# A change to a kernel

A Trainium2 kernel in raw Bass. Each change is traced through the code before it is run; then its result is given, and at the end why.

## The inputs

From the reference program:

~~~python
kernel_name = 'mk_prb_d1_jaxref_r2_6b548a'
_drawn_inputs = setup_inputs
def setup_inputs(seed: int=0):
    np.random.seed(seed)
    _w = jnp.asarray
    def _L0_attn_setup():
        import jax, jax.numpy as jnp
        import numpy as np
        N, B, C = (144, 64, 512)
        H = 16
        P_PER_TASK = 4
        NUM_TASKS = 7
        def _prompt_mask(n, p, num_tasks, dtype):
            P = (num_tasks + 1) * p
            r = jnp.arange(n)[:, None]
            c = jnp.arange(n)[None, :]
            blocked = (c < P) & ~((r < P) & (r >= c // p * p))
            return jnp.where(blocked, -jnp.inf, 0.0).astype(dtype)
        key = jax.random.key(seed)
        k1, k2, k3 = jax.random.split(key, 3)
        x = jax.random.normal(k1, (N, B, C), dtype=jnp.float32)
        Wqkv = jax.random.normal(k2, (3 * C, C), dtype=jnp.float32) * 0.02
        bqkv = jnp.zeros((3 * C,), dtype=jnp.float32)
        Wproj = jax.random.normal(k3, (C, C), dtype=jnp.float32) * 0.02
        bproj = jnp.zeros((C,), dtype=jnp.float32)
        return {'x': x, 'Wqkv': Wqkv, 'bqkv': bqkv, 'Wproj': Wproj, 'bproj': bproj}
    _L0_attn_in = _L0_attn_setup()
    def _L0_ffn_setup():
        import jax, jax.numpy as jnp
        import numpy as np
        FP8_MAX = 448.0
        SCALE = 1.0
        _FP8_DTYPE = getattr(jnp, 'float8_e4m3fn', jnp.float16)
        def quantize_e4m3(t, scale):
            return jnp.clip(t / scale, -FP8_MAX, FP8_MAX).astype(_FP8_DTYPE)
        key = jax.random.key(seed)
        kx, kw = jax.random.split(key)
        B, N, C, F = (8, 2048, 512, 512)
        x = jax.random.normal(kx, (B, N, C), dtype=jnp.float32)
        weight = jax.random.normal(kw, (F, C), dtype=jnp.float32) * 0.02
        bias = jnp.zeros((F,), dtype=jnp.float32)
        return {'x': x, 'weight': weight, 'bias': bias}
    _L0_ffn_in = _L0_ffn_setup()
    _d = {'L0_attn_x': _L0_attn_in['x'], 'L0_attn_Wqkv': _L0_attn_in['Wqkv'], 'L0_attn_bqkv': _L0_attn_in['bqkv'], 'L0_attn_Wproj': _L0_attn_in['Wproj'], 'L0_attn_bproj': _L0_attn_in['bproj'], 'L0_ffn_weight': _L0_ffn_in['weight'], 'L0_ffn_bias': _L0_ffn_in['bias']}
    _x0 = _d['L0_attn_x']
    _d['L0_attn_x'] = jax.random.normal(jax.random.fold_in(jax.random.key(seed), 1), (8, 2048, 512), dtype=_x0.dtype)
    del _x0
    return _d
def setup_inputs(seed=0):
    import zlib
    import numpy as np
    out = dict(_drawn_inputs(seed))
    spreads = {'L0_attn_bqkv': (0.0, 0.1), 'L0_attn_bproj': (0.0, 0.1), 'L0_ffn_bias': (0.0, 0.1)}
    factors = {}
    for name, (base, spread) in spreads.items():
        noise = np.random.default_rng([zlib.crc32(name.encode()), seed]).standard_normal(out[name].shape)
        drawn = base * np.exp(spread * noise) if base else spread * noise
        out[name] = jnp.asarray(drawn.astype(out[name].dtype))
    for name, factor in factors.items():
        out[name] = (out[name] * factor).astype(out[name].dtype)
    return out
~~~

## The kernel

This version passes the check below. Parts that the changes do not touch are left out, as marked.

~~~python
from contextlib import ExitStack
import concourse.bass as bass
from concourse import mybir
F32 = mybir.dt.float32
F16 = mybir.dt.float16
BF16 = mybir.dt.bfloat16
FP8 = mybir.dt.float8e4
I32 = mybir.dt.int32
ALU = mybir.AluOpType
ACT = mybir.ActivationFunctionType
AX_X = mybir.AxisListType.X
AX_XY = mybir.AxisListType.XY
P = 128
N = 8
B = 2048
C = 512
H = 16
D = C // H
KC = C // P
QKV = 3 * C
EPS = 1e-5
PROMPT = 4
TILES = N * B // P
PAIR = 2 * N
QUAD = 4 * C
# ... lines 26 to 33 stand in the diff
    return UNITS * g + r + max(0, r - 4)
def keys_of(n):
    return PROMPT if n % N < PROMPT else N
def key_units(n):
    return [(units_before(n) + q, 4 * q) for q in range(1 if n % N < PROMPT else 2)]
def heavy_count(i, n):
    return i * N + (n // N) * 4 + max(0, n % N - 3)
def last_unit(n):
    return units_before(n + 1) - 1
def tile_count(i, n):
    return i * PAIR + (n + 1)
def ring_count(i, n, size):
    return i * (PAIR // size) + n // size + 1
def unit_count(i, u):
    return i * (2 * UNITS) + (u + 1)
# ... lines 49 to 61 stand in the diff
    return IN_TURN.index(t)
def tile(i, n):
    return i * PAIR + n
def summed_turn(t):
    return SUMMED.index(t) + 1
def live(i, j, lag):
    return not isinstance(i, int) or 0 <= i * PAIR + j - lag < TILES
def at(i, j, first_slot):
    return isinstance(i, int) and (i, j) == (0, first_slot)
def run_slots(eng, slot):
    for j in range(PAIR):
        slot(0, j)
    for i in range(1, TILES // PAIR):
        for j in range(PAIR):
            slot(i, j)
    for j in range(ENDING - TILES):
        slot(TILES // PAIR, j)
def attention_and_fp8_linear(nc, x, Wqkv, bqkv, Wproj, bproj, Wffn, bffn, out):
# ... lines 80 to 82 left out
    with ExitStack() as ctx:
# ... lines 84 to 114 left out
        stats = sb("stats", [P, 6], F32)
        mean_var = sb("mean_var", [P, 2, 2], F32)
# ... lines 117 to 128 left out
        q_first = sb("q_first", [P, C], F32)
# ... lines 130 to 142 left out
        q_ps = tuple(bank(f"q_ps{k}") for k in range(4))
# ... lines 144 to 205 left out
        mean_var_ready = sem("mean_var_ready")
# ... lines 207 to 214 left out
        q_summed, k_summed, v_summed, lin_summed = (
            sem(n) for n in ("q_summed", "k_summed", "v_summed", "lin_summed"))
        k_kept, v_kept, lin_rounded = (sem(n) for n in ("k_kept", "v_kept", "lin_rounded"))
        qk_multiplied = sem("qk_multiplied")
        q_copied = sem("q_copied")
        first_key_multiplied = sem("first_key_multiplied")
        qk_reduced = sem("qk_reduced")
# ... lines 222 to 239 left out
        def late_bank(t):
            return {0: proj_ps, 1: q_ps[0], 2: q_ps[1], 3: q_ps[2]}[(late_turn(t) - 1) % 4] if t >= FIRST_LATE else proj_ps
# ... lines 242 to 249 left out
        def late_products_place(t, q):
            if t >= TILES - 2:
                at = (0, 2 * N * C)[TILES - 1 - t] + q * QUAD
                return kv[:, at:at + QUAD]
            return prod_pv[:, (units_before(t) + q) % PRODS, :]
        def second_p(t):
            at = 4 * H * SHARED.index(t)
            return q_ps[3][:, at:at + 4 * H].rearrange("p (h m) -> p h m", m=4)
        minus_ident = x16[:, 0, 0:P]
        banks = (lin_ps, proj_ps, k_ps, v_ps, *q_ps)
        KEYS, VALUES, QUERIES, PROJ = range(4)
        w_loaded = (wk_loaded, wv_loaded, wq_loaded, wproj_loaded)
        PART_BANKS = (lin_ps, proj_ps, v_ps, q_ps[0], q_ps[1], q_ps[2], lin_ps, proj_ps,
                      q_ps[0], q_ps[1], q_ps[2], lin_ps, lin_ps, proj_ps, lin_ps, proj_ps)
        PART_AFTER = {6: 0, 7: 1, 8: 3, 9: 4, 10: 5, 11: 6, 12: 11, 13: 7, 14: 12, 15: 13}
        SCALE_OF = (0, 0, 1, 2)
        TOP_BANKS = (q_ps[3], q_ps[3], lin_ps)
# ... lines 267 to 281 left out
        def _(sp):
# ... lines 283 to 295 left out
            def slot(i, j):
                if live(i, j, 0) and i * PAIR + j >= 4:
                    n = j
                    after(sp, x_lo_ready, tile_count(i, n - 4))
                    load_x(i, n)
                if live(i, j, L_RES):
                    n = j - L_RES
                    after(sp, y_stored[n % 4], 16 * (ring_count(i, n, 4) - 1))
                    sp.dma_start(xs[:, n % 4, :],
                                 x_v[n % N, i + n // PAIR, (n // N) % 2]).then_inc(res_loaded[n % 4], 16)
                if at(i, j, L_SPLIT):
                    sp.wait_ge(v_bias_projected, 1)
                if live(i, j, L_SPLIT):
                    n = j - L_SPLIT
                    after(sp, o_lo_ready, tile_count(i, n))
                    sp.sem_inc(o_split_seen, 1)
# ... lines 312 to 331 stand in the diff
                    sp.dma_start(bo_all, bproj.partition_broadcast(P)).then_inc(out_biases_loaded, 16)
# ... lines 333 to 343 stand in the diff
                                               wffn_16[:, o * C:(o + 1) * C]).then_inc(wffn_transposed, 16)
                if live(i, j, L_PROJ):
                    n = j - L_PROJ
                    after(sp, y_added[n % 2], 16 * ring_count(i, n, 2))
                    sp.dma_start(out_v[n % N, i + n // PAIR, (n // N) % 2],
                                 xs[:, n % 4, :]).then_inc(y_stored[n % 4], 16)
            def ending():
                sp.wait_ge(x_lo_ready, TILES)
                for t in range(LATE_XS, TILES):
                    sp.dma_start(xn[:, t % 4, :], x_v[t % N, t // PAIR, (t // N) % 2]).then_inc(x_loaded[t % 4], 16)
                def load_residual(t):
                    sp.wait_ge(y_stored[t % 4], 16 * (ring_count(0, t, 4) - 1))
                    sp.dma_start(xs[:, t % 4, :], x_v[t % N, t // PAIR, (t // N) % 2]).then_inc(res_loaded[t % 4], 16)
                def store(t):
                    if t >= FIRST_LATE:
                        sp.wait_ge(late_y_ready, late_turn(t))
# ... lines 360 to 384 left out
        def _(pool):
# ... lines 386 to 419 left out
            def probabilities(i, n, keys):
# ... lines 421 to 425 left out
                after(pool, last_key_multiplied, min(heavy_count(i, n - 2), heavy_count(0, TILES - N - 1)))
# ... lines 427 to 429 left out
            def shift(i, n):
                keys = keys_of(n)
# ... lines 432 to 440 left out
            def first_key(i, n):
                after(pool, q_copied, heavy_count(i, n))
# ... lines 443 to 445 left out
                nc.gpsimd.tensor_tensor(prod_qk[:, row, :], q_first[:, :], k_all[:, (n // N) % 2, key, :],
                                        ALU.mult).then_inc(first_key_multiplied, 1)
            def add_residual(i, n):
                after(pool, proj_scaled, tile_count(i, n))
                if tile(i, n) < BIASED:
                    after(pool, bias_added[n // 2 % 2], 16 * ring_count(i, n, 4))
                else:
                    pool.wait_ge(res_loaded[n % 4], 16 * ring_count(i, n, 4))
                nc.gpsimd.dma_start(xs[:, n % 4, :], projected[:, n % 2, :],
                                    accum_op=ALU.add).then_inc(y_added[n % 2], 16)
            def add_bias(i, n):
                for t in (n, n + 1):
                    after(pool, res_loaded[t % 4], 16 * ring_count(i, n, 4))
                nc.gpsimd.dma_start(xs[:, n % 4:n % 4 + 2, :], out_bias[:, :, :],
                                    accum_op=ALU.add).then_inc(bias_added[n // 2 % 2], 16)
            def products(i, n, u, m0):
                v = v_all[:, (n // N) % 2, :, m0:m0 + 4].rearrange("p (h d) m -> p h d m", d=D)
                p = probs[:, n % 2, :, m0:m0 + 4].unsqueeze(2).broadcast_to([P, H, D, 4])
                o = prod_pv[:, u % PRODS, :].rearrange("p (h d m) -> p h d m", d=D, m=4)
                if m0:
                    v, p, o = v[:, :, :, 0:3], p[:, :, :, 0:3], o[:, :, :, 0:3]
                after(pool, probs_ready, tile_count(i, n))
                after(pool, v_kept, tile_count(i, N * (n // N) + m0 + 3))
# ... lines 469 to 481 stand in the diff
                                            ALU.mult).then_inc(out_bias_ready, 1)
                if at(i, j, L_PV):
                    pool.wait_ge(wffn_transposed, 16 * KC)
                    pool.wait_ge(out_bias_kept, 32)
                if live(i, j, L_PV):
                    n = j - L_PV
                    probabilities(i, n, keys_of(n))
# ... lines 489 to 495 stand in the diff
                if live(i, j, L_CENTRE):
                    n = j - L_CENTRE
                    after(pool, var_ready, tile_count(i, n))
                    after(pool, xn_ready, tile_count(i, n - 2))
                    nc.gpsimd.tensor_tensor(rstd[:, n % 2, :], var_eps[:, :], minus_half[:, :],
                                            ALU.pow).then_inc(rstd_ready, 1)
                if live(i, j, L_NORM):
                    n = j - L_NORM
                    after(pool, x_hi_q_ready, tile_count(i, n))
                    nc.gpsimd.tensor_tensor(x16[:, n % 2, C:2 * C], xn[:, n % 4, :], x16[:, n % 2, 0:C],
                                            ALU.subtract).then_inc(x_lo_ready, 1)
                if live(i, j, L_PV):
                    n = j - L_PV
                    for unit in key_units(n)[1:]:
                        products(i, n, *unit)
                if live(i, j, L_FIRST) and keys_of(j - L_FIRST) == N:
                    first_key(i, j - L_FIRST)
                if live(i, j, L_PROJ):
                    add_residual(i, j - L_PROJ)
            def late_products(t, q):
# ... lines 516 to 521 left out
                if t >= TILES - 2:
                    pool.wait_ge(qk_multiplied, units_before(TILES - N))
                    pool.wait_ge(first_key_multiplied, heavy_count(0, TILES - N - 1))
# ... lines 525 to 562 left out
        def _(act):
            def high_parts(first, last):
                for w in range(first, last):
# ... lines 566 to 568 left out
                    nc.scalar.activation(hi[:, c, col:col + 512], PART_BANKS[w][:, :], ACT.Copy,
                                         scale=scale_at(what)).then_inc(w_hi_ready, 1)
            def preset_k():
                nc.scalar.activation(k_ps[:, :], k_bias[:, :], ACT.Copy).then_inc(k_preset, 1)
            def last_key_products(i, n, first, last):
                u = key_units(n)[1][0]
                after(act, probs_ready, tile_count(i, n))
                after(act, v_kept, tile_count(i, N * (n // N) + N - 1))
                after(act, pv_summed, unit_count(i, u - PRODS))
                for h in range(first, last):
                    step = nc.scalar.activation(prod_pv[:, u % PRODS, :].rearrange("p (c m) -> p c m", m=4)[:, h * D:(h + 1) * D, 3],
                                                v_all[:, (n // N) % 2, h * D:(h + 1) * D, N - 1], ACT.Copy,
                                                scale=probs[:, n % 2, h, N - 1:N])
                if last == H:
                    step.then_inc(last_key_multiplied, 1)
            def preset_q(i, n):
                after(act, qk_multiplied, unit_count(i, last_unit(n - 4)))
                if i * PAIR + n == 0:
                    act.wait_ge(q_bias_ready, 1)
# ... lines 588 to 602 stand in the diff
                    keys = keys_of(n)
                    after(act, shifted_ready, tile_count(i, n))
# ... lines 605 to 617 stand in the diff
                    after(act, mean_var_ready, tile_count(i, n))
                    after(act, rstd_ready, tile_count(i, n - 1))
                    nc.scalar.activation(var_eps[:, :], mean_var[:, r, 1:2], ACT.Copy, bias=EPS).then_inc(var_ready, 1)
                    after(act, centred_ready, tile_count(i, n - 1))
                    nc.scalar.activation(minus_mean[:, :], mean_var[:, r, 0:1], ACT.Copy,
                                         scale=-1.0).then_inc(minus_mean_ready, 1)
                if live(i, j, L_SPLIT):
                    n = j - L_SPLIT
                    after(act, pv_summed, unit_count(i, last_unit(n)))
                    after(act, oT_moved[n % OT], 16 * (ring_count(i, n, OT) - 1))
                    after(act, oT_moved[(n - 2) % OT], 16 * ring_count(i, n - 2, OT))
                    nc.scalar.activation(o16[:, n % 2, 0:C], o_nat[:, n % 2, :], ACT.Copy).then_inc(o_hi_ready, 1)
                if live(i, j, L_NORM):
                    n = j - L_NORM
                    after(act, centred_ready, tile_count(i, n))
                    after(act, rstd_ready, tile_count(i, n))
                    nc.scalar.activation(xn[:, n % 4, :], xn[:, n % 4, :], ACT.Copy,
                                         scale=rstd[:, n % 2, :]).then_inc(xn_ready, 1)
                if live(i, j, L_CENTRE):
                    n = j - L_CENTRE
# ... lines 638 to 640 left out
                if live(i, j, L_NORM):
                    n = j - L_NORM
# ... lines 643 to 645 left out
                    nc.scalar.activation(x16[:, n % 2, 0:C], xn[:, n % 4, :], ACT.Copy)
                    nc.scalar.activation(x8[:, n % 2, :], xn[:, n % 4, :], ACT.Copy,
                                         saturate=False).then_inc(x_hi_q_ready, 1)
                if live(i, j, L_PROJ):
                    n = j - L_PROJ
                    after(act, proj_summed, tile_count(i, n))
                    after(act, y_added[n % 2], 16 * (ring_count(i, n, 2) - 1))
                    nc.scalar.activation(projected[:, n % 2, :], proj_ps[:, :], ACT.Copy,
                                         scale=out_scale[:, 0:1]).then_inc(proj_scaled, 1)
                if live(i, j, L_LIN):
                    n = j - L_LIN
                    after(act, lin_summed, tile_count(i, n))
                    after(act, proj_preset, tile_count(i, n - 1))
                    nc.scalar.activation(linear16[:, :], lin_ps[:, :], ACT.Copy).then_inc(lin_rounded, 1)
                    if at(i, j, L_LIN):
                        act.wait_ge(v_bias_projected, 1)
                        act.wait_ge(out_bias_summed, 1)
                    after(act, lin_rounded, tile_count(i, n))
# ... lines 664 to 669 stand in the diff
                    n = j - L_KV
                    g = n // N
                    after(act, k_summed, tile_count(i, n))
                    after(act, qk_multiplied, unit_count(i, UNITS * (g - 1) - 1))
                    nc.scalar.activation(k_all[:, g % 2, n % N, :], k_ps[:, :], ACT.Copy).then_inc(k_kept, 1)
                if live(i, j, L_KV) and live(i, j + 1, L_KV):
                    after(act, k_kept, tile_count(i, j - L_KV))
                    preset_k()
                if live(i, j, L_PV) and keys_of(j - L_PV) == N:
                    last_key_products(i, j - L_PV, H // 2, H)
                if at(i, j, L_KV):
                    high_parts(2 * KC, 3 * KC)
                if live(i, j, L_KV):
                    n = j - L_KV
                    g = n // N
                    after(act, v_summed, tile_count(i, n))
                    after(act, pv_multiplied, unit_count(i, UNITS * (g - 1) - 1))
                    nc.scalar.activation(v_all[:, g % 2, :, n % N], v_ps[:, :], ACT.Copy).then_inc(v_kept, 1)
            def exponentials(t, shifted_sem, count):
                keys = keys_of(t)
# ... lines 690 to 693 left out
            def copy_query(t):
                act.wait_ge(q_summed, t + 1)
                act.wait_ge(first_key_multiplied, heavy_count(0, t - 1))
                nc.scalar.activation(q_first[:, :], q_ps[t % 4][:, :], ACT.Copy).then_inc(q_copied, 1)
            def split_o(t, summed, turned):
# ... lines 699 to 701 left out
                nc.scalar.activation(o16[:, h, 0:C], o_nat[:, h, :], ACT.Copy).then_inc(o_hi_ready, 1)
            def scale_projected(t):
                act.wait_ge(proj_summed, t + 1)
                act.wait_ge(y_added[t % 2], 16 * (ring_count(0, t, 2) - 1))
                nc.scalar.activation(projected[:, t % 2, :], proj_ps[:, :], ACT.Copy,
                                     scale=out_scale[:, 0:1]).then_inc(proj_scaled, 1)
            def round_linear(t):
                act.wait_ge(lin_summed, turn(t))
                act.wait_ge(proj_preset, turn(t) - 1)
                nc.scalar.activation(linear16[:, :], lin_ps[:, :], ACT.Copy).then_inc(lin_rounded, 1)
            def preset_late(t):
# ... lines 713 to 719 left out
                nc.scalar.activation(late_bank(t)[:, :], linear16[:, :], ACT.Copy,
                                     scale=out_unscale[:, 0:1]).then_inc(proj_preset, 1)
            def high_of_turned(t):
                act.wait_ge(o_turned_sum, summed_turn(t))
                act.wait_ge(q_summed, TILES)
                if t - XT in SUMMED:
                    act.wait_ge(proj_summed, turn(t - XT))
                nc.scalar.activation(late_oT(t)[:, 0:KC, :].rearrange("p c b -> p (c b)"), sum_bank(t)[:, :],
                                     ACT.Copy).then_inc(late_hi_ready, 1)
            def low_of_turned(t):
                act.wait_ge(o_rest_ready, summed_turn(t))
                nc.scalar.activation(late_oT(t)[:, KC:2 * KC, :].rearrange("p c b -> p (c b)"), sum_bank(t)[:, :],
                                     ACT.Copy).then_inc(late_lo_ready, 1)
            def ending():
# ... lines 734 to 738 left out
                nc.scalar.activation(minus_ident, ident[:, :], ACT.Copy, scale=-1.0).then_inc(minus_ident_ready, 1)
# ... lines 740 to 779 left out
        def _(pe):
# ... lines 781 to 809 left out
            turn_parts(0, KC + 2)
            turn_tops(0)
            spread_scale(0)
            turn_parts(KC + 2, 2 * KC)
            def split_products(acc, t, w_hi, w_lo, col, first=True):
                parts = [(c, w, c) for c in range(KC) for w in (w_hi, w_lo)] + [(KC + c, w_hi, c) for c in range(KC)]
                for k, (tc, w, c) in enumerate(parts):
                    last = nc.tensor.matmul(acc[:, :], t[:, tc, :], w[:, c, col:col + 512],
                                            start=first and k == 0, stop=k == len(parts) - 1,
                                            skip_group_check=not first)
                return last
            def wait_for_lin(i, j):
                if live(i, j, L_LIN):
                    n = j - L_LIN
                    after(pe, xT8_moved[n % 2], 16 * ring_count(i, n, 2))
                    after(pe, lin_rounded, tile_count(i, n - 1))
# ... lines 826 to 839 stand in the diff
                if live(i, j, L_PROJ):
                    n = j - L_PROJ
                    after(pe, oT_moved[n % OT], 16 * ring_count(i, n, OT))
                    after(pe, proj_preset, tile_count(i, n))
                    wait_for_lin(i, j)
                    split_products(proj_ps, oT[:, n % OT, :, :], wproj_hi, wproj_lo, 0, first=False).then_inc(proj_summed, 1)
                if live(i, j, L_LIN) and not live(i, j, L_PROJ):
                    wait_for_lin(i, j)
                if live(i, j, L_LIN):
                    n = j - L_LIN
                    x8_pairs = xT8[:, tile(i, n) % XT8, :, :].bitcast(FP8).rearrange("p j (t e) -> p j t e", e=2)
                    for c in range(KC):
                        last = nc.tensor.matmul(lin_ps[:, :], x8_pairs[:, c // 2, :, c % 2], wffn_q[:, c, :],
                                                start=c == 0, stop=c == KC - 1)
                    last.then_inc(lin_summed, 1)
                if live(i, j, L_KV):
                    n = j - L_KV
# ... lines 857 to 860 left out
                    if at(i, j, L_KV):
# ... lines 862 to 865 left out
                    if at(i, j, L_Q):
                        pe.wait_ge(w_ready, 3 * KC)
                        open_banks(*q_ps)
                    after(pe, v_kept, tile_count(i, n - 1))
                    split_products(v_ps, t, wqkv_hi, wqkv_lo, 2 * C).then_inc(v_summed, 1)
                if live(i, j, L_Q):
                    n = j - L_Q
                    after(pe, q_preset, tile_count(i, n))
                    split_products(q_ps[n % 4], xT[:, n % XT, :, :], wqkv_hi, wqkv_lo, 0,
                                   first=False).then_inc(q_summed, 1)
                if at(i, j, L_Q):
# ... lines 877 to 886 left out
            def sum_unit(t, q):
# ... lines 888 to 897 left out
                units = len(key_units(t))
# ... lines 899 to 967 left out
        def _(dve):
# ... lines 969 to 1010 left out
                step.then_inc(factor_steps, 1)
                dve.wait_ge(factor_steps, s)
                if s == 1:
                    nc.vector.scalar_tensor_tensor(out=exp_scale[:, :], in0=unscale_at(KEYS), scalar=float(D) ** -0.5,
                                                   in1=unscale_at(QUERIES), op0=ALU.mult, op1=ALU.mult).then_inc(scales_ready, 1)
                else:
                    nc.vector.tensor_tensor(out_scale[:, :], unscale_at(VALUES), unscale_at(PROJ), ALU.mult)
                    nc.vector.tensor_tensor(out_unscale[:, :], scale_at(VALUES), scale_at(PROJ),
                                            ALU.mult).then_inc(scales_ready, 1)
            def low_parts(first, last):
                for w in range(first, last):
                    hi, lo, c, col, what = part_place(w)
                    dve.wait_ge(w_hi_ready, w + 1)
                    nc.vector.scalar_tensor_tensor(out=lo[:, c, col:col + 512], in0=PART_BANKS[w][:, :],
                                                   scalar=scale_at(what), in1=hi[:, c, col:col + 512],
                                                   op0=ALU.mult, op1=ALU.subtract).then_inc(w_ready, 1)
            def scores_of_unit(i, n, u, m0):
                after(dve, q_summed, tile_count(i, n))
                after(dve, k_kept, tile_count(i, N * (n // N) + m0 + 3))
                after(dve, qk_reduced, unit_count(i, u - 1))
                shared = keys_of(n) == N and m0 == 0
                row = n % 2
                first_row, keys = (1, 3) if shared else (row, 4)
                m1 = m0 + 1 - row if shared else m0
                k = k_all[:, (n // N) % 2, m1:m1 + keys, :]
                qb = q_ps[n % 4][:, :].unsqueeze(1).broadcast_to([P, keys, C])
                nc.vector.tensor_tensor(prod_qk[:, first_row:first_row + keys, :], qb, k, ALU.mult).then_inc(qk_multiplied, 1)
                after(dve, qk_multiplied, unit_count(i, u))
                if shared:
                    after(dve, first_key_multiplied, heavy_count(i, n))
                after(dve, shifted_ready, tile_count(i, n - 2))
                nc.vector.tensor_reduce(scores[:, n % 2, :, m0:m0 + 4].rearrange("p h m -> p m h"),
                                        prod_qk[:, row:row + 4, :].rearrange("p m (h d) -> p m h d", d=D), AX_X,
                                        ALU.add).then_inc(qk_reduced, 1)
            def softmax_sum(i, n):
                keys = keys_of(n)
                after(dve, exps_ready, tile_count(i, n))
                after(dve, inv_ready, tile_count(i, n - 1))
                nc.vector.tensor_reduce(row_sum[:, :], exps[:, n % 4, :, 0:keys], AX_X, ALU.add).then_inc(sum_ready, 1)
                after(dve, sum_ready, tile_count(i, n))
                after(dve, probs_ready, tile_count(i, n - 4))
                nc.vector.reciprocal(inv_sum[:, n % 4, :], row_sum[:, :]).then_inc(inv_ready, 1)
            def largest_scores(i, n):
                after(dve, qk_reduced, unit_count(i, last_unit(n)))
                nc.vector.tensor_reduce(row_max[:, n % 2, :], scores[:, n % 2, :, 0:keys_of(n)], AX_X,
                                        ALU.max).then_inc(max_ready, 1)
            def slot(i, j):
                if at(i, j, L_STATS):
                    largest_of_rows(KEYS)
                if at(i, j, 3):
                    largest_of_rows(VALUES)
                    largest_with_bias(KEYS)
                    scale_of(0)
                    keep_scale(0)
                    low_parts(0, KC)
                if at(i, j, 4):
                    low_parts(KC, 2 * KC)
                    largest_of_rows(QUERIES)
                    scale_of(1)
                if at(i, j, 5):
# ... lines 1071 to 1077 stand in the diff
                    nc.vector.tensor_scalar(clipped, wffn_nat, CHIP_FP8_MAX, -CHIP_FP8_MAX, ALU.min,
                                            ALU.max).then_inc(wffn_clipped, 1)
                    nc.vector.tensor_scalar(half_w, wffn_nat, 0.5, FP8_MAX / 2, ALU.mult, ALU.min).then_inc(wffn_halved, 1)
                    dve.wait_ge(wffn_halved, 1)
                    nc.vector.tensor_scalar(q_half, half_w, -FP8_MAX / 2, None, ALU.max,
                                            saturate=False).then_inc(q_half_ready, 1)
                    low_parts(3 * KC, 3 * KC + 2)
# ... lines 1085 to 1091 stand in the diff
                                                   op0=ALU.mult, op1=ALU.add).then_inc(wffn_halved, 1)
                    dve.wait_ge(wffn_halved, 2)
                    for e in range(2):
                        of_pair = lambda t: t.rearrange("p (q n e) -> p q e n", e=2, n=P)[:, :, e, :]
                        nc.vector.scalar_tensor_tensor(out=wffn_16.rearrange("p (q e n) -> p q e n", e=2, n=P)[:, :, e, :],
                                                       in0=of_pair(q_half), scalar=2.0, in1=of_pair(q_apart),
                                                       op0=ALU.mult, op1=ALU.add).then_inc(wffn_joined, 1)
                    low_parts(3 * KC + 2, 4 * KC)
                    dve.wait_ge(v_bias_loaded, 16)
                    v_bias = v_bias_col[:, :].unsqueeze(2).broadcast_to([P, KC, P])
                    nc.vector.tensor_scalar(oT[:, 0, 0:KC, :], v_bias, scale_at(VALUES), None,
                                            ALU.mult).then_inc(v_bias_split, 1)
                    dve.wait_ge(v_bias_split, 1)
# ... lines 1105 to 1111 stand in the diff
                if live(i, j, L_STATS):
                    n = j - L_STATS
                    after(dve, x_loaded[n % 4], 16 * ring_count(i, n, 4))
                    after(dve, mean_var_ready, tile_count(i, n - 1))
                    nc.vector.bn_stats(stats[:, :], xn[:, n % 4, :]).then_inc(stats_ready, 1)
                    after(dve, minus_mean_ready, tile_count(i, n - 2))
                    after(dve, stats_ready, tile_count(i, n))
                if live(i, j, L_SUM):
                    n = j - L_SUM
                    units = len(key_units(n))
                    place = units_before(n) % PRODS
                    after(dve, pv_multiplied, unit_count(i, last_unit(n)))
                    if units == 2:
                        after(dve, last_key_multiplied, heavy_count(i, n))
                    after(dve, o_lo_ready, tile_count(i, n - 2))
                    nc.vector.tensor_reduce(o_nat[:, n % 2, :],
                                            prod_pv[:, place:place + units, :].rearrange("p q (c m) -> p c q m", m=4),
                                            AX_XY, ALU.add).then_inc(pv_summed, units)
                if live(i, j, L_STATS):
                    n = j - L_STATS
                    nc.vector.bn_aggr(mean_var[:, n % 2, :], stats[:, :]).then_inc(mean_var_ready, 1)
                if live(i, j, L_QK):
                    n = j - L_QK
                    scores_of_unit(i, n, *key_units(n)[0])
                if live(i, j, L_SOFT):
                    softmax_sum(i, j - L_SOFT)
                if live(i, j, L_QK):
                    n = j - L_QK
                    keys = keys_of(n)
                    for u, m0 in key_units(n)[1:]:
                        scores_of_unit(i, n, u, m0)
                    largest_scores(i, n)
            def second_probabilities(t):
                dve.wait_ge(inv_ready, t + 1)
                dve.wait_ge(qk_multiplied, units_before(TILES))
                nc.vector.tensor_tensor(second_p(t), exps[:, t % 4, :, 4:N],
                                        inv_sum[:, t % 4, :].unsqueeze(2).broadcast_to([P, H, 4]),
                                        ALU.mult).then_inc(late_p_ready, 1)
            def second_products(t):
                v = v_all[:, (t // N) % 2, :, 4:N].rearrange("p (h d) m -> p h d m", d=D)
                p = second_p(t).unsqueeze(2).broadcast_to([P, H, D, 4])
                o = late_products_place(t, 1).rearrange("p (h d m) -> p h d m", d=D, m=4)
                dve.wait_ge(late_p_ready, SHARED.index(t) + 1)
                dve.wait_ge(v_kept, TILES)
                if t >= TILES - 2:
                    dve.wait_ge(first_key_multiplied, heavy_count(0, TILES - N - 1))
# ... lines 1158 to 1168 left out
                                               in1=late_xs(t), op0=ALU.mult, op1=ALU.add).then_inc(late_y_ready, 1)
            def sum_keys(t):
                if t in SHARED:
                    dve.wait_ge(late_pv_multiplied, SHARED.index(t) + 1)
                    dve.wait_ge(pv_multiplied, units_before(t))
                else:
                    dve.wait_ge(pv_multiplied, units_before(t + 1))
                    dve.wait_ge(o_lo_ready, TILES - 7)
                both = (prod_pv[:, units_before(t) % PRODS:units_before(t) % PRODS + 2, :] if t not in SHARED else
                        kv[:, 2 * N * C:2 * N * C + 2 * QUAD].rearrange("p (q x) -> p q x", q=2))
                nc.vector.tensor_reduce(o_nat[:, late_half(t), :], both.rearrange("p q (c m) -> p c q m", m=4),
                                        AX_XY, ALU.add).then_inc(pv_summed, 2)
            def low_half_of_o(t):
                h = late_half(t)
                dve.wait_ge(o_hi_ready, {TILES - 4: TILES - 6, TILES - 2: TILES - 5}[t])
                nc.vector.tensor_tensor(o16[:, h, C:2 * C], o_nat[:, h, :], o16[:, h, 0:C],
                                        ALU.subtract).then_inc(late_o_lo_ready, 1)
            def ending():
                for t in range(TILES - 3, TILES):
                    dve.wait_ge(q_copied, heavy_count(0, t))
                    scores_of_unit(0, t, *key_units(t)[0])
                    softmax_sum(0, t - 2)
                    scores_of_unit(0, t, *key_units(t)[1])
                    largest_scores(0, t)
                t = TILES - 1
                dve.wait_ge(max_ready, TILES)
                dve.wait_ge(exps_ready, t - 1)
                nc.vector.tensor_tensor(shifted[:, t % 2, :, :], scores[:, t % 2, :, :],
                                        row_max[:, t % 2, :].unsqueeze(2).broadcast_to([P, H, N]),
                                        ALU.subtract).then_inc(late_shifted, 1)
                softmax_sum(0, t - 1)
                second_probabilities(t - 2)
                second_products(t - 2)
                late_sum(t - 7)
                softmax_sum(0, t)
                sum_keys(TILES - 4)
                late_sum(TILES - 7)
                second_probabilities(TILES - 2)
                second_products(TILES - 2)
# ... lines 1208 to 1232 left out
~~~

## The check

Each version is built for the chip and then run in the instruction-level simulator with its race detector on. The run must end, and the outputs must be finite and agree with the reference within bounds. A version can fail by a data race, a semaphore race, a deadlock, NaN or inf, wrong values, a read of memory that it has not written, or a refusal by the build. The simulator fills memory that was never written with NaN and refuses most reads of bytes that still belong to an earlier tile.

## Change 1, to the kernel above

~~~diff
--- before.py
+++ after.py
@@ -26,8 +26,8 @@
 UNITS = 12
 FP8_MAX = 448.0
 CHIP_FP8_MAX = 240.0
-L_STATS, L_CENTRE, L_NORM, L_KV, L_Q, L_FIRST, L_QK, L_SHIFT, L_SOFT, L_PV, L_SUM, L_RES, L_SPLIT, L_LIN, L_BIAS, L_PROJ = \
-    1, 2, 3, 4, 5, 7, 8, 9, 10, 11, 12, 12, 13, 14, 14, 15
+L_STATS, L_CENTRE, L_NORM, L_FP8, L_KV, L_Q, L_FIRST, L_QK, L_SHIFT, L_SOFT, L_PV, L_SUM, L_RES, L_SPLIT, L_LIN, \
+    L_BIAS, L_PROJ = 1, 2, 3, 4, 5, 6, 8, 9, 10, 11, 12, 13, 13, 14, 15, 15, 16
 XT, XT8, OT, PRODS = 4, 12, 2, 4
 def units_before(n):
     g, r = n // N, n % N
@@ -49,13 +49,13 @@
 def after(eng, sem, count):
     if not isinstance(count, int) or count > 0:
         eng.wait_ge(sem, count)
-ENDING = TILES + 5
+ENDING = TILES + 6
 SUMMED = (TILES - 7, TILES - 6, TILES - 5, TILES - 3, TILES - 1)
 SHARED = (TILES - 3, TILES - 2)
 IN_TURN = (TILES - 9, TILES - 8, TILES - 7, TILES - 6, TILES - 5, TILES - 3, TILES - 4, TILES - 1, TILES - 2)
 FIRST_LATE = TILES - 8
 LATE_XS = TILES - 4
-BIASED = ENDING - 15
+BIASED = ENDING - L_PROJ
 def turn(t):
     return IN_TURN[0] + 1 + IN_TURN.index(t)
 def late_turn(t):
@@ -312,20 +312,22 @@
                     after(sp, proj_summed, tile_count(i, n - OT))
                     sp.sem_inc(oT_free_seen, 1)
                     sp.dma_start_transpose(oT[:, n % OT, :, :], o16[:, n % 2, :]).then_inc(oT_moved[n % OT], 16)
-                if live(i, j, L_NORM):
-                    n = j - L_NORM
+                if live(i, j, L_FP8):
+                    n = j - L_FP8
                     after(sp, x_hi_q_ready, tile_count(i, n))
                     sp.sem_inc(x_hi_q_seen, 1)
                     after(sp, lin_summed, tile_count(i, n - XT8))
                     sp.sem_inc(xT8_free_seen, 1)
                     sp.dma_start_transpose(xT8[:, tile(i, n) % XT8, :, :],
                                            x8[:, n % 2, :].bitcast(F16)).then_inc(xT8_moved[n % 2], 16)
+                if live(i, j, L_NORM):
+                    n = j - L_NORM
                     after(sp, x_lo_ready, tile_count(i, n))
                     sp.sem_inc(x_lo_seen, 1)
                     after(sp, q_summed, tile_count(i, n - XT))
                     sp.sem_inc(xT_free_seen, 1)
                     sp.dma_start_transpose(xT[:, n % XT, :, :], x16[:, n % 2, :]).then_inc(xT_moved[n % XT], 16)
-                if at(i, j, L_KV):
+                if at(i, j, 4):
                     sp.dma_start(wproj_nat, Wproj.rearrange("(j p) c -> p j c", p=P)).then_inc(wproj_loaded, 16)
                     with nc.allow_non_contiguous_dma(reason="512 numbers, once"):
                         sp.dma_start(v_bias_col[:, :], bqkv[2 * C:3 * C].rearrange("(k p) -> p k", p=P)).then_inc(v_bias_loaded, 16)
@@ -333,11 +335,11 @@
                     sp.dma_start(bffn_all, bffn.partition_broadcast(P)).then_inc(out_biases_loaded, 16)
                     sp.dma_start(wffn_nat.rearrange("p (j c) -> p j c", c=C),
                                  Wffn.rearrange("(j p) c -> p j c", p=P)).then_inc(wffn_loaded, 16)
-                if at(i, j, 10):
+                if at(i, j, 11):
                     sp.wait_ge(out_bias_ready, 1)
                     for r in range(2):
                         sp.dma_start(out_bias[:, r, :], bias_rest).then_inc(out_bias_kept, 16)
-                if at(i, j, 8):
+                if at(i, j, 9):
                     sp.wait_ge(wffn_joined, 2)
                     for o in range(KC):
                         sp.dma_start_transpose(wffn_q[:, :, o * P:(o + 1) * P],
@@ -469,13 +471,13 @@
                 after(pool, pv_summed, unit_count(i, u - PRODS))
                 nc.gpsimd.tensor_tensor(o, v, p, ALU.mult).then_inc(pv_multiplied, 1)
             def slot(i, j):
-                if at(i, j, L_KV):
+                if at(i, j, 4):
                     scale_bias(k_bias, bk_loaded, KEYS, k_bias_ready)
-                if at(i, j, L_KV + 1):
+                if at(i, j, 5):
                     scale_bias(q_bias, bq_loaded, QUERIES, q_bias_ready)
-                if at(i, j, 7):
+                if at(i, j, 8):
                     scale_out_biases()
-                if at(i, j, 9):
+                if at(i, j, 10):
                     pool.wait_ge(out_bias_summed, 1)
                     split_into_rows(bo_all, out_bias_rows)
                     nc.gpsimd.tensor_scalar(bias_rest, bo_all, out_scale[:, 0:1], 1.0, ALU.mult,
@@ -489,7 +491,7 @@
                     products(i, n, *key_units(n)[0])
                 if live(i, j, L_SHIFT):
                     shift(i, j - L_SHIFT)
-                if live(i, j, L_BIAS) and j % 2 == 0 and tile(i, j - L_BIAS) < BIASED:
+                if live(i, j, L_BIAS) and (j - L_BIAS) % 2 == 0 and tile(i, j - L_BIAS) < BIASED:
                     add_bias(i, j - L_BIAS)
                 if live(i, j, L_SPLIT):
                     low_half_of_o(i, j - L_SPLIT)
@@ -588,15 +590,15 @@
                     act.wait_ge(banks_opened, 2)
                 nc.scalar.activation(q_ps[n % 4][:, :], q_bias[:, :], ACT.Copy).then_inc(q_preset, 1)
             def slot(i, j):
-                if at(i, j, L_KV):
+                if at(i, j, 4):
                     high_parts(0, KC)
                     act.wait_ge(k_bias_ready, 1)
                     act.wait_ge(banks_opened, 1)
                     preset_k()
                     high_parts(KC, 2 * KC)
-                if at(i, j, 6):
+                if at(i, j, 7):
                     high_parts(3 * KC, 3 * KC + 2)
-                if at(i, j, 7):
+                if at(i, j, 8):
                     high_parts(3 * KC + 2, 4 * KC)
                 if live(i, j, L_SOFT):
                     n = j - L_SOFT
@@ -605,13 +607,6 @@
                     after(act, probs_ready, tile_count(i, n - 4))
                     nc.scalar.activation(exps[:, n % 4, :, 0:keys], shifted[:, n % 2, :, 0:keys], ACT.Exp,
                                          scale=exp_scale[:, 0:1]).then_inc(exps_ready, 1)
-                if live(i, j, L_FIRST) and keys_of(j - L_FIRST) == N:
-                    n = j - L_FIRST
-                    after(act, q_summed, tile_count(i, n))
-                    after(act, first_key_multiplied, heavy_count(i, n - 1))
-                    nc.scalar.activation(q_first[:, :], q_ps[n % 4][:, :], ACT.Copy).then_inc(q_copied, 1)
-                if live(i, j, L_Q):
-                    preset_q(i, j - L_Q)
                 if live(i, j, L_CENTRE):
                     n = j - L_CENTRE
                     r = n % 2
@@ -664,6 +659,13 @@
                     after(act, proj_scaled, tile_count(i, n - 1))
                     nc.scalar.activation(proj_ps[:, :], linear16[:, :], ACT.Copy,
                                          scale=out_unscale[:, 0:1]).then_inc(proj_preset, 1)
+                if live(i, j, L_FIRST) and keys_of(j - L_FIRST) == N:
+                    n = j - L_FIRST
+                    after(act, q_summed, tile_count(i, n))
+                    after(act, first_key_multiplied, heavy_count(i, n - 1))
+                    nc.scalar.activation(q_first[:, :], q_ps[n % 4][:, :], ACT.Copy).then_inc(q_copied, 1)
+                if live(i, j, L_Q):
+                    preset_q(i, j - L_Q)
                 if live(i, j, L_PV) and keys_of(j - L_PV) == N:
                     last_key_products(i, j - L_PV, 0, H // 2)
                 if live(i, j, L_KV):
@@ -826,14 +828,14 @@
             def slot(i, j):
                 if at(i, j, L_KV):
                     pe.wait_ge(w_ready, KC)
-                if at(i, j, 6):
+                if at(i, j, 7):
                     pe.wait_ge(scales_ready, 3)
                     turn_parts(3 * KC, 3 * KC + 2)
-                if at(i, j, 7):
+                if at(i, j, 8):
                     turn_parts(3 * KC + 2, 4 * KC)
                 if at(i, j, L_LIN):
                     pe.wait_ge(wffn_transposed, 16 * KC)
-                if at(i, j, 8):
+                if at(i, j, 9):
                     pe.wait_ge(v_bias_split, 2)
                     pe.wait_ge(w_ready, 4 * KC)
                     split_products(proj_ps, oT[:, 0, :, :], wproj_hi, wproj_lo, 0).then_inc(v_bias_projected, 1)
@@ -1071,7 +1073,7 @@
                     keep_scale(1)
                     low_parts(2 * KC, 3 * KC)
                     largest_of_rows(PROJ)
-                if at(i, j, 6):
+                if at(i, j, 7):
                     scale_of(2)
                     keep_scale(2)
                     dve.wait_ge(wffn_loaded, 16)
@@ -1085,7 +1087,7 @@
                     dve.wait_ge(wffn_clipped, 1)
                     nc.vector.tensor_scalar(q_small, clipped, 1.0, None, ALU.mult, saturate=False).then_inc(small_ready, 1)
                     nc.vector.tensor_scalar(q_half_small, clipped, 0.5, None, ALU.mult, saturate=False).then_inc(small_ready, 1)
-                if at(i, j, 7):
+                if at(i, j, 8):
                     dve.wait_ge(q_half_ready, 1)
                     dve.wait_ge(small_ready, 2)
                     nc.vector.scalar_tensor_tensor(out=q_apart, in0=q_half_small, scalar=-2.0, in1=q_small,
@@ -1105,7 +1107,7 @@
                     nc.vector.scalar_tensor_tensor(out=oT[:, 0, KC:2 * KC, :], in0=v_bias,
                                                    scalar=scale_at(VALUES), in1=oT[:, 0, 0:KC, :],
                                                    op0=ALU.mult, op1=ALU.subtract).then_inc(v_bias_split, 1)
-                if at(i, j, 9):
+                if at(i, j, 10):
                     dve.wait_ge(v_bias_projected, 1)
                     dve.wait_ge(out_biases_scaled, 1)
                     nc.vector.tensor_tensor(bo_all, proj_ps[:, :], bo_all, ALU.add).then_inc(out_bias_summed, 1)
~~~

### Trace

**Step 1. Hunks in order.**
- Constants: a new `L_FP8` = 4 is added, and every lag from `L_KV` up grows by one (KV 5, Q 6, FIRST 8, QK 9, SHIFT 10, SOFT 11, PV 12, SUM 13, RES 13, SPLIT 14, LIN 15, BIAS 15, PROJ 16).
- `ENDING` = TILES + 6 = 134, and `BIASED` = 134 - 16.
- SP: the `xT8` transpose moves to `L_FP8`, touching x8, xT8, `xT8_moved`, `x_hi_q_seen` and `xT8_free_seen`. The `xT` transpose stays at `L_NORM`. Constant loads stay at slot 4; others become 11 and 9.
- Pool: one-time work at slots 4, 5, 8, 10. The `add_bias` parity is now `(j - L_BIAS) % 2`.
- ACT: one-time work at 4, 7, 8. The `q_first` copy (reads `q_ps`, increments `q_copied`) and `preset_q` (writes `q_ps`) move from before the CENTRE block to after the `proj_preset` activation.
- PE: one-time work at 7, 8, 9.
- DVE: one-time work at 7, 8, 10.

**Step 2. Tuple and tail.** There are seventeen names and seventeen values. TILES = 128, so the tail is slots 128 to 133. The last KV tile is 132 - 5 = 127 and the last Q tile is 133 - 6 = 127. The last QK tile is 133 - 9 = 124 (was 132 - 8 = 124), and the last PROJ tile is 117 (was 132 - 15 = 117). `BIASED` stays 118. FP8 reaches tile 127 in slot 131. The hand-over to `ending()` is at the same tiles.

**Step 3. Does lag 16 break indices?** At i = 1, j = 0, n = -16: `tile_count` = 16 - 15 = 1, `i + n // PAIR` = 0, `(n // N) % 2` = 0, `ring_count(1, -16, 4)` = 4 - 4 + 1 = 1. `live(0, j, 16)` is false for every j. No printed `at(...)` uses 16. The indices are right.

**Step 4. Bias parity.** n must be even so that `n % 4:n % 4 + 2` stays inside xs. With lag 15, j is odd and n is even. `add_bias(n)` in slot n + 15 needs residuals n and n + 1, loaded in slots n + 13 and n + 14. The last is n = 116 at i = 8, j = 3: n = -12, `ring_count` = 32 - 3 + 1 = 30 = 116 // 4 + 1. It agrees.

**Step 5. FP8 transpose later.** Tile n goes in SP slot n + 4 and waits `lin_summed` for n - 12, produced in PE slot n + 3. The `xT` transpose in slot n + 3 waits `q_summed` for n - 4, from PE slot n + 2. ACT rewrites x8[n % 2] for tile n + 2 in slot n + 5; its waits (lines 643 to 645) are left out. The transposition it would wait on is issued in slot n + 4, so the schedule has no cycle. The high half of x16 reaches SP through `x_lo_ready`, because Pool waited `x_hi_q_ready` before that increment.

**Step 6. Start-up.** ACT's `high_parts(2 * KC, 3 * KC)` is at `L_KV`, now slot 5; DVE's `low_parts(2 * KC, 3 * KC)` is also in slot 5. ACT slot 5 needs `mean_var_ready` of tile 3 from DVE slot 4 and k of tile 0 from PE slot 5. Neither needs DVE slot 5's low parts. PE waits `w_ready, 3 * KC` in slot 6. `preset_q` for tile 0 waits `banks_opened, 2`, opened in PE slot 6 before its v product. Nothing cyclic is visible; lines 862 to 865 are left out.

**Step 7. Does the moved ACT block deadlock?** In slot s, ACT before the block waits `proj_summed` for s - 16 and `lin_summed` for s - 15, both issued by PE before its Q product. PE's Q product alone needs this slot's `q_preset`. Pool needs `q_copied` only in `first_key`, after its CENTRE and NORM work. No cycle arises.

**Step 8. What did the old position of the copy order?** The copy reads `q_ps[n % 4]` on ACT. DVE reads the same bank in `nc.vector.tensor_tensor(prod_qk[...], qb, k, ALU.mult)`. The Trainium skill's PSUM page says ScalarE and VectorE on one bank and quadrant at once raise a collision, reads against reads included. So the two reads must be ordered. In the loop `scores_of_unit` waits `q_summed`, `k_kept` and `qk_reduced` before this multiply, and never `q_copied`. Only `ending` has `dve.wait_ge(q_copied, heavy_count(0, t))`.

In the old version, tile 4 was copied in ACT slot 11 and multiplied in DVE slot 12. DVE slot 12's STATS (n = 11) waited `minus_mean_ready` for tile 9, incremented by ACT in slot 11 after the copy. `o_lo_ready` in SUM gave a second chain: tile 12 - 12 - 2 = -2 is void there, but in the tail, tile 118 came through `o_hi_ready` in ACT slot 131, after tile 124's copy. These indirect waits carried the order.

**Step 9. The same by hand now.** Tile 4 is copied in ACT slot 12, after CENTRE and NORM. Its multiply is in DVE slot 13. DVE slot 13 waits, beside its own `mean_var_ready` and `stats_ready`, in order:
- `x_loaded` of tile 12, and `minus_mean_ready` for tile 10 (ACT slot 12, now before the copy);
- SUM of tile 0: `pv_multiplied` of tile 0 (Pool slot 12, issued before `first_key`). Tile 0 has one unit, so `last_key_multiplied` is not awaited, and `o_lo_ready` is void;
- `q_summed` of tile 4 (PE slot 10), `k_kept` of tile 3 (ACT slot 8), and the previous `qk_reduced`.

Then the multiply issues. `first_key_multiplied`, which would imply the copy, is waited only after it. `softmax_sum` waits `exps_ready` of tile 2 from ACT slot 13, which follows the copy, but comes after unit 0. Hence nothing orders ACT's read of `q_ps[0]` with DVE's.

**Step 10. A middle and a late trip.** Take s % 8 = 4, s = 60: ACT copies tile 52, DVE slot 61 multiplies it. `minus_mean_ready` is tile 58, before the copy. SUM is tile 48, a light tile with no `last_key_multiplied`. `o_lo_ready` is tile 46, whose ACT `o_hi_ready` in slot 60 now precedes the copy. The heavy SUM tiles fall at s % 8 < 4, exactly where no copy occurs. In the tail, tile 124 is copied in slot 132 and multiplied in slot 133; SUM's `o_lo_ready` is tile 118 from slot 132, also before the copy. The gap is present for every heavy tile until `ending`.

**Step 11. preset_q.** It writes `q_ps[n % 4]` after `qk_multiplied` of n - 4; for a heavy n - 4 the last unit comes behind DVE's `first_key_multiplied` wait, which implies the copy of n - 4. PE waits `q_preset`. That write is ordered.

**Step 12. Weighing.** Indices, tail counts and one-time work hold, and no deadlock is visible. The move of the `q_first` copy behind the ACT increments that DVE observes leaves the ACT and DVE reads of one PSUM bank unordered, first for tile 4. The reservation is that both are reads, so the report depends on bank conflicts being caught. The forecast is a PSUM bank conflict.

Verdict before the run: it fails with a data race (chance of passing: 15 in 100).

### Result

The version failed with a data race.

~~~text
PsumBankConflict: PSUM bank conflict (core 0): DVE READ(q_ps0) and the earlier Activation READ(q_ps0) both use PSUM bank 4, partitions 0-31, and nothing orders them: the earlier instruction is Activation instruction #110 and engine DVE is only synchronized with Activation instructions through #105.
Prior Instruction I-6325 : ACT Activation wait:S[q_summed]>=5 out=[dt.float32@q_first_set:[[512, 128], [1, 512]]] in=[dt.float32@q_ps0_set:[[512, 128], [1, 512]], 0, 1, 0] func=ActivationFunctionType.Copy  update:S[q_copied]++1
Current Instruction I-20990 : DVE TensorTensor wait:S[qk_reduced]>=4 out=[dt.float32@prod_qk_set+512:[[2560, 128], [1, 1536]]] in=[dt.float32@q_ps0_set:[[512, 128], [0, 3], [1, 512]], dt.float32@kv_set+512:[[16384, 128], [1, 1536]]] op=AluOpType.mult  update:S[qk_multiplied]++1
~~~

## Trying a fix

Step 9 found this fault: Activation instruction #110 is tile 4's copy (`q_summed` >= 5), while DVE, synchronized only through #105, multiplies from `q_ps0`. A repair must make every shared unit in `scores_of_unit` wait `q_copied`, which mends all heavy tiles and keeps the block's new place.

~~~diff
--- before.py
+++ after.py
@@ -1032,4 +1032,6 @@
                 after(dve, qk_reduced, unit_count(i, u - 1))
                 shared = keys_of(n) == N and m0 == 0
+                if shared:
+                    after(dve, q_copied, heavy_count(i, n))
                 row = n % 2
                 first_row, keys = (1, 3) if shared else (row, 4)
~~~

The copy of tile n is the `heavy_count(i, n)`-th increment of `q_copied`, the count Pool already uses, so the multiply now follows the copy. The second unit follows on DVE. DVE slot n + 9 waits for ACT slot n + 8, whose printed waits reach no later DVE slot, so no cycle appears. In `ending` the wait merely repeats. The remaining risk is a second fault hidden behind the first, likely at left-out waits around x8. Chance of passing: 85 in 100.

The patched version passed the check.

The run confirms that waiting for `q_copied` before the multiply closes the reported conflict; the patched version was not run on a chip. It cures the fault and keeps the copy's new place. ACT's queue is in order, so the multiply, and the DVE work behind it, now also waits for the ACT work in front of the copy. "must" is too strong: moving the `first_key_multiplied` wait above the multiply would also order it. The forecast's x8 risk was a guess at left-out lines.

## Why change 1 failed

The deciding rule is from the Trainium skill's PSUM page: two engines must not use one bank and quadrant at once, two reads included. Before the change, DVE's `minus_mean_ready` wait, met only after the copy on ACT, kept tile 4's reads apart. A chip would be harmed whenever the reads overlap: as a rule error 1004, and mostly wrong data in the colliding reads. That overlap was not run.

The trace in hindsight. Step 9 decided it, with steps 8 and 10 giving the lost protection and its extent; on a recount their slots and tiles hold.

The result settles step 12's doubt: the checker does report two reads. Step 5 rested partly on lines 643 to 645 and step 6 on lines 862 to 865, all left out; the patched version's pass shows no fault there. The `o_lo_ready` chain of steps 8 and 10 passes through Pool's unprinted `low_half_of_o`, but tile 4 does not depend on it.

To carry over. When an instruction moves behind a semaphore increment on its own engine, list the other engines' waits on that increment and check whether one of them was all that ordered two conflicting accesses to shared memory. Two engines' reads of one PSUM bank and quadrant count as a conflict too.
